# A change to a kernel

A Trainium2 kernel in raw Bass for eight cores. Each change is traced through the code before it is run; then its result is given, and at the end why.

## The inputs

From the reference program:

~~~python
kernel_name = 'mk_sandwich_d1_jaxref_2048_db4f90'
def setup_inputs(seed: int = 0):
    np.random.seed(seed)
    _w = jnp.asarray
    def _L0_attn_setup():
        import jax, jax.numpy as jnp
        import numpy as np
        N_HEADS = 32
        N_KV_HEADS = 8
        ROPE_THETA = 10000.0
        def _rope(x):
            B, S, H, D = x.shape
            inv_freq = 1.0 / ROPE_THETA ** (jnp.arange(0, D, 2, dtype=jnp.float32) / D)
            ang = jnp.arange(S, dtype=jnp.float32)[:, None] * inv_freq[None, :]
            cos = jnp.cos(ang)[None, :, None, :].astype(x.dtype)
            sin = jnp.sin(ang)[None, :, None, :].astype(x.dtype)
            x1 = x[..., 0::2]
            x2 = x[..., 1::2]
            r1 = x1 * cos - x2 * sin
            r2 = x1 * sin + x2 * cos
            return jnp.stack([r1, r2], axis=-1).reshape(B, S, H, D)
        key = jax.random.key(seed)
        ks = jax.random.split(key, 5)
        dim, kv_dim = (2048, 512)
        B, S = (2, 1024)
        s = 0.02
        return {'x': jax.random.normal(ks[0], (B, S, dim), dtype=jnp.float32), 'wq': jax.random.normal(ks[1], (dim, dim), dtype=jnp.float32) * s, 'wk': jax.random.normal(ks[2], (dim, kv_dim), dtype=jnp.float32) * s, 'wv': jax.random.normal(ks[3], (dim, kv_dim), dtype=jnp.float32) * s, 'wo': jax.random.normal(ks[4], (dim, dim), dtype=jnp.float32) * s}
    _L0_attn_in = _L0_attn_setup()
    def _L0_ffn_setup():
        import jax, jax.numpy as jnp
        import numpy as np
        @jax.custom_vjp
        def ste_sign(x):
            return jnp.sign(x)
        def _ste_fwd(x):
            return (jnp.sign(x), None)
        def _ste_bwd(_, g):
            return (g,)
        ste_sign.defvjp(_ste_fwd, _ste_bwd)
        D_MODEL = 2048
        D_HIDDEN = 8192
        key = jax.random.key(seed)
        k_x, k_up, k_dn = jax.random.split(key, 3)
        x = jax.random.normal(k_x, (2, 2048, D_MODEL), dtype=jnp.float32)
        up_weight = jax.random.normal(k_up, (D_HIDDEN, D_MODEL), dtype=jnp.float32) * 0.02
        down_weight = jax.random.normal(k_dn, (D_MODEL, D_HIDDEN), dtype=jnp.float32) * 0.02
        up_scale = jnp.ones((D_HIDDEN,), dtype=jnp.float32)
        down_scale = jnp.ones((D_MODEL,), dtype=jnp.float32)
        output_scale = jnp.ones((1,), dtype=jnp.float32)
        return {'x': x, 'up_weight': up_weight, 'down_weight': down_weight, 'up_scale': up_scale, 'down_scale': down_scale, 'output_scale': output_scale}
    _L0_ffn_in = _L0_ffn_setup()
    _d = {
        "L0_attn_x": _L0_attn_in["x"],
        "L0_attn_wq": _L0_attn_in["wq"],
        "L0_attn_wk": _L0_attn_in["wk"],
        "L0_attn_wv": _L0_attn_in["wv"],
        "L0_attn_wo": _L0_attn_in["wo"],
        "L0_ffn_up_weight": _L0_ffn_in["up_weight"],
        "L0_ffn_down_weight": _L0_ffn_in["down_weight"],
        "L0_ffn_up_scale": _L0_ffn_in["up_scale"],
        "L0_ffn_down_scale": _L0_ffn_in["down_scale"],
        "L0_ffn_output_scale": _L0_ffn_in["output_scale"],
    }
    _x0 = _d["L0_attn_x"]
    _d["L0_attn_x"] = jax.random.normal(jax.random.fold_in(jax.random.key(seed), 1), (2, 4096, 2048), dtype=_x0.dtype)
    del _x0
    return _d
~~~

## The kernel

This version passes the check below. Parts that the changes do not touch are left out, as marked.

~~~python
import numpy as np
from contextlib import ExitStack
import concourse.bass as bass
import concourse.mybir as mybir
from concourse.bass_utils import run_bass_kernel_spmd
F32 = mybir.dt.float32
BF16 = mybir.dt.bfloat16
FP8 = mybir.dt.float8e4
AF = mybir.ActivationFunctionType
ALU = mybir.AluOpType
PAIRS = [(8 * pp + j, 8 * pp + 4 + j) for pp in range(4) for j in range(4)]
ORDER = (2, 3, 4, 5, 6, 7, 0, 1)
KEYS = [4 * g + i for g in (0, 2, 3, 4, 5, 6, 7, 1) for i in range(4)]
# ... lines 14 to 66 stand in the diff
    x = nc.dram_tensor("x", [4096, 2048], F32, kind="ExternalInput")
    wq = nc.dram_tensor("wq", [2048, 2048], F32, kind="ExternalInput")
    wk = nc.dram_tensor("wk", [512, 2048], F32, kind="ExternalInput")
    wv = nc.dram_tensor("wv", [256, 4096], F32, kind="ExternalInput")
    wo = nc.dram_tensor("wo", [512, 8192], F32, kind="ExternalInput")
    upw = nc.dram_tensor("upw", [4096, 4096], F32, kind="ExternalInput")
    dnw = nc.dram_tensor("dnw", [4096, 4096], F32, kind="ExternalInput")
    ups = nc.dram_tensor("ups", [128, 64], F32, kind="ExternalInput")
    dns = nc.dram_tensor("dns", [1, 2048], F32, kind="ExternalInput")
    outsc = nc.dram_tensor("outsc", [1, 1], F32, kind="ExternalInput")
    tabs = nc.dram_tensor("tabs", [1024, 1024], F32, kind="ExternalInput")
    ident = nc.dram_tensor("ident", [128, 128], F32, kind="ExternalInput")
    out = nc.dram_tensor("out", [1024, 2048], F32, kind="ExternalOutput")
    xr2sp = nc.dram_tensor("xr2sp", [1024, 2048], F32, kind="Internal")
    xnsp = nc.dram_tensor("xnsp", [1024, 8192], BF16, kind="Internal")
    scr_up = nc.dram_tensor("scr_up", [4096, 4096], FP8, kind="Internal")
    scr_dn = nc.dram_tensor("scr_dn", [4096, 4096], FP8, kind="Internal")
    g = ExitStack()
    BASE = 16512
    def at(name, kb, n, dt):
        return nc.alloc_sbuf_tensor_at(name, [128, n], dt, offset=BASE + int(kb * 1024))
    KT = at("KT", 0, 4 * 4096, BF16)
    VT = at("VT", 32, 4 * 4096, BF16)
    QA = at("QA", 64, 16 * 512, BF16)
    xnT0 = at("xnT0", 80, 16 * 512, BF16)
    R1 = at("R1", 96, 16 * 512, BF16)
# ... lines 93 to 99 stand in the diff
    ups_sb = at("ups_sb", 200.5, 64, F32)
# ... lines 101 to 108 stand in the diff
    junk = [at("junk0", 73, 2048, BF16), at("junk1", 172, 2048, BF16)]
# ... lines 110 to 136 stand in the diff
    def hid(hc):
        t, o = ((hidt[0], hc) if hc < 32 else (hidt[1], hc - 32) if hc < 40
                else (hidt[2], hc - 40) if hc < 48 else (hidt[3], hc - 48))
        return t[:, o * 512:(o + 1) * 512]
    def fbank(c):
        if c >= FIRST_UB:
# ... lines 143 to 156 stand in the diff
             "dnr", "c_dns", "dsc", "nv3", "ln3", "rs3", "o1", "o2",
             "xo0", "xo1", "xo2", "xo3", "so")
    S = {}
    for n in names:
        S[n] = g.enter_context(nc.semaphore(n))
    rope_no = {}
    for j, gr in enumerate(ORDER):
        for pp in range(2):
            rope_no["k", pp, gr] = len(rope_no) + 1
    for ch in CH:
        if ch[0] in "kq":
            rope_no[ch] = len(rope_no) + 1
    q_order = [ch for ch in CH if ch[0] == "q"]
    reload = []
    for gr, behind in ((7, ("v", 1, 1)), (2, ("v", 6, 1)), (3, ("v", 7, 1)), (4, ("v", 2, 1)),
                       (5, ("v", 3, 1)), (3, ("k", 3, 5)), (2, ("k", 3, 4)), (7, ("k", 3, 3)),
                       (6, ("k", 3, 2)), (1, ("k", 3, 7))):
# ... lines 174 to 176 left out
    for i, (gr, behind) in enumerate(reload):
# ... lines 178 to 182 left out
    for prior, ch in zip(users, users[1:]):
        if prior[2] != ch[2]:
            retab.append((ch[2], prior))
        tab_no[ch] = 4 + len(retab)
    for pi in range(16):
        tab_no["q", 1, pi] = 4 + len(retab)
    def sync_prog(e):
        e.dma_start(out=ups_sb[:], in_=ups[:]).then_inc(S["c_sm"], 16)
        e.dma_start(out=os_sb[:], in_=outsc.ap().to_broadcast([128, 1])).then_inc(S["c_sm"], 16)
        for i in range(32):
            gr, j = ORDER[i // 4], i // 4
            if i >= 4:
                e.wait_ge(S["nrm"], i - 3)
            e.dma_start(out=xb[i % 4][:], in_=x[gr * 512 + (i % 4) * 128:gr * 512 + (i % 4 + 1) * 128, :]
                        ).then_inc(S["xl%d" % (i % 4)], 16)
# ... lines 198 to 206 stand in the diff
                        e.wait_ge(S["spl1"], 16 * 4)
# ... lines 208 to 240 stand in the diff
                up_load(e, k)
        for k in range(32):
# ... lines 243 to 248 left out
        for k in range(8):
            e.dma_start(out=dnr[k][:], in_=scr_dn[(24 + k) * 128:(25 + k) * 128, :]
# ... lines 251 to 253 left out
    def table(e, j):
        if j >= 2:
            e.wait_ge(S["ro"], 2 * (j - 1))
        e.dma_start(out=tab[j % 2][:], in_=tabs[ORDER[j] * 128:(ORDER[j] + 1) * 128, :]
                    ).then_inc(S["tb%d" % (j % 2)], 16)
    def up_load(e, k):
        q = k % 32
        if k < 4:
            e.wait_ge(S["fdone"], NO["w", 3, 3] + 1)
        else:
            e.wait_ge(S["fdone"], NO["u", (k - 4) // 32, 2 * ((k - 4) % 32) + 1] + 1)
        if k < 32:
            e.wait_ge(S["f0s0"], 16 * (q + 1))
            e.wait_ge(S["f0s1"], 16 * (q + 1))
        e.dma_start(out=upb[k % 4][:], in_=scr_up[q * 128:(q + 1) * 128, :]
                    ).then_inc(S["up%d" % (k % 4)], 16)
# ... lines 270 to 276 stand in the diff
            r = k - 4
            if r % 8 == 7:
# ... lines 279 to 281 left out
        e.dma_start(out=dnb[k % 4][:], in_=scr_dn[q * 128:(q + 1) * 128, :]
                    ).then_inc(S["dn%d" % (k % 4)], 16)
    def gpsimd_prog(e):
        e.dma_start(out=id_bf[:], in_=ident[:]).then_inc(S["c_id"], 16)
# ... lines 286 to 290 left out
        for j, gr in enumerate(ORDER):
            if gr:
                e.wait_ge(S["tpE"], 8 * (j + 1))
                e.dma_start(out=xnsp[gr * 128:(gr + 1) * 128, :], in_=xnT(gr)[:]
                            ).then_inc(S["spl%d" % (gr % 2)], 16)
# ... lines 296 to 301 left out
            if j == 4:
                e.dma_start(out=wk_sb[3][:], in_=wk[384:512, :]).then_inc(S["w_k23"], 16)
# ... lines 304 to 340 stand in the diff
        pi = qi % 16
        e.dma_start(out=wq_sb[qi % 2][:], in_=wq[pi * 128:(pi + 1) * 128, :]
                    ).then_inc(S["wq%d" % (qi % 2)], 16)
    def f0_load(e, i):
        w = upw if i < 64 else dnw
        q, hf = (i % 64) // 2, i % 2
        if i >= 2:
            e.wait_ge(S["fb"], i - 1)
        e.dma_start(out=f0i[hf][:], in_=w[q * 128:(q + 1) * 128, hf * 2048:(hf + 1) * 2048]
                    ).then_inc(S["f0l%d" % hf], 16)
    def tensor_prog(e):
        def transposes(i):
            e.wait_ge(S["nrm"], i + 1)
            for h in range(2):
                if i >= 1:
                    e.wait_ge(S["tpE"], 2 * (i - 1) + h + 1)
                dst = bank(h).bitcast(BF16)
# ... lines 358 to 361 left out
        def v_tile(i):
            gr = ORDER[i // 4]
# ... lines 364 to 373 left out
        def k_group(j, pp):
            gr = ORDER[j]
# ... lines 376 to 381 left out
            for dc in range(16):
                m = e.matmul(bank(2 + i % 2), wk_sb[pp][:, dc * 128:(dc + 1) * 128],
                             xnT(gr)[:, dc * 512:(dc + 1) * 512], start=(dc == 0), stop=(dc == 15))
            m.then_inc(S["kmm"], 1)
        def fill(c, k):
            kind, a, b = CH[c]
            dst = bank(fbank(c))
            if k == 0:
                if FIRST_TB <= c < FIRST_TB + 4:
# ... lines 391 to 398 stand in the diff
                    if (a - 1, b) in have:
                        e.wait_ge(S["r%d" % (b % 2)], 16 * have[a - 1, b])
                m = e.matmul(dst, wk_sb[a][:, k * 128:(k + 1) * 128], xnT(b)[:, k * 512:(k + 1) * 512],
                             start=(k == 0), stop=(k == 15))
                end = k == 15
            elif kind == "v":
                if k == 0:
                    e.wait_ge(S["w_v23"], 16)
                half, tl = k // 8, 2 * b + k // 8
                for dc in range(2 * (k % 8), 2 * (k % 8) + 2):
                    m = e.matmul(dst[:, half * 256:(half + 1) * 256],
                                 xnT(a)[:, dc * 512 + tl * 128:dc * 512 + (tl + 1) * 128],
                                 wv_sb[1][:, dc * 256:(dc + 1) * 256],
                                 start=(dc == 0), stop=(dc == 15))
                end = k == 15
            elif kind == "q":
                qi = 16 * a + b
                if k == 0:
                    e.wait_ge(S["wq%d" % (qi % 2)], 16 * (qi // 2 + 1))
                    if a == 1 and b == 0:
                        e.wait_ge(S["r1"], 16 * have[2, 1])
                src = R1 if a else xnT0
                m = e.matmul(dst, wq_sb[qi % 2][:, k * 128:(k + 1) * 128], src[:, k * 512:(k + 1) * 512],
                             start=(k == 0), stop=(k == 15))
# ... lines 423 to 447 stand in the diff
                             xn2T[:, k * 512:(k + 1) * 512], start=(k == 0), stop=(k == 15))
                end = k == 15
            if end:
                m.then_inc(S["fdone"], 1)
        def score(m):
            u, s = m // 32, m % 32
            kc, pi = KEYS[s], u % 16
            pp, qt = pi // 4, (QB if u >= 16 else QA)
            if s == 0:
# ... lines 457 to 463 stand in the diff
                             KT[r:r + 64, pp * 4096 + kc * 128:pp * 4096 + (kc + 1) * 128],
                             qt[r:r + 64, pi * 512:(pi + 1) * 512], start=True, stop=True)
            t.then_inc(S["sc"], 1)
# ... lines 467 to 492 stand in the diff
            transposes(i)
# ... lines 494 to 499 left out
        for k in range(16):
            fill(0, k)
        v_tile(31)
        k_group(7, 0)
# ... lines 504 to 521 stand in the diff
        for half in range(2):
            for dq in range(4):
                bk = 4 * ((dq + half) % 2)
                if half == 1 and dq == 3:
                    e.wait_ge(S["dnr"], 16 * 8)
                    for tl in range(4):
                        e.wait_ge(S["dev"], 16 + 4 + tl + 1)
                        for hc in range(64):
                            m = e.matmul(bank(bk + tl), hid(hc)[:, tl * 128:(tl + 1) * 128],
                                         dnr[hc // 8][:, (hc % 8) * 512:(hc % 8 + 1) * 512],
                                         start=(hc == 0), stop=(hc == 63))
                        m.then_inc(S["dd"], 1)
                    continue
                if half == 0 and dq == 0:
# ... lines 536 to 542 stand in the diff
                    L = 32 * half + 8 * dq + k
                    e.wait_ge(S["dn%d" % (L % 4)], 16 * (L // 4 + 1))
                    for hh in range(8):
                        hc = 8 * k + hh
                        for tl in range(4):
                            if hc == 0 and (dq >= 2 or (half == 1 and dq == 0)):
                                e.wait_ge(S["dev"], 16 * half + 4 * (dq - 2) + tl + 1)
                            m = e.matmul(bank(bk + tl), hid(hc)[:, tl * 128:(tl + 1) * 128],
                                         dnb[L % 4][:, hh * 512:(hh + 1) * 512],
                                         start=(hc == 0), stop=(hc == 63))
                            if hc == 63:
# ... lines 554 to 561 stand in the diff
                        fill(c, k)
    def scalar_prog(e):
        def rstd(dst, tmp, var, scale, ln, rs, k):
            e.activation(tmp, var, AF.Ln, bias=epsb[:], scale=scale).then_inc(ln, 1)
            e.wait_ge(ln, k + 1)
            e.activation(dst, tmp, AF.Exp, scale=-0.5).then_inc(rs, 1)
# ... lines 568 to 600 left out
        e.wait_ge(S["kmm"], 16)
# ... lines 602 to 620 stand in the diff
                rstd_1(4 + i)
# ... lines 622 to 626 left out
        e.wait_ge(S["fev"], FIRST_UB)
        e.wait_ge(S["xst"], 16 * 8)
        for tl in range(2):
            xo_load(e, tl)
        for tl in range(4):
# ... lines 632 to 635 left out
        for tl in range(4, 6):
            xo_load(e, tl)
        e.wait_ge(S["fdone"], NCH)
        for tl in range(6, 8):
            xo_load(e, tl)
        for tl in range(4, 8):
            rstd_3(tl)
            out_store(e, tl)
    def xo_load(e, tl):
        if tl >= 2 and tl < 6:
            e.wait_ge(S["o2"], tl - 1)
        e.dma_start(out=xo[tl][:], in_=xr2sp[tl * 128:(tl + 1) * 128, :]
                    ).then_inc(S["xo%d" % (tl if tl < 2 else tl % 2 if tl < 6 else tl - 4)], 16)
# ... lines 649 to 651 left out
    def vector_prog(e):
        rc = [0]
# ... lines 654 to 660 stand in the diff
            e.tensor_tensor(t[:, 512:1024], t[:, 512:1024], tab[tb][:, 512:1024],
                            ALU.mult).then_inc(S["rp"], 1)
            e.wait_ge(S["rp"], k + 1)
            e.tensor_tensor(dst, t[:, 0:512], t[:, 512:1024], ALU.add).then_inc(S["ro"], 1)
# ... lines 665 to 676 left out
        def evac_t(i):
            j, gr, tl = i // 4, ORDER[i // 4], i % 4
# ... lines 679 to 693 left out
        def rope_k(i):
            j, pp = i // 2, i % 2
            gr = ORDER[j]
# ... lines 697 to 701 left out
        def evac(c):
            kind, a, b = CH[c]
            src = bank(fbank(c))
            e.wait_ge(S["fdone"], c + 1)
# ... lines 706 to 710 left out
            elif kind == "q":
                if a:
                    e.wait_ge(S["tb1"], 16 * tab_no["q", 1, b])
                rope(src, a, (QB if a else QA)[:, b * 512:(b + 1) * 512], S["fev"], c + 1)
            elif kind == "v":
                kc = 4 * a + 2 * b
                for p in range(2):
                    t = e.tensor_copy(
                        VT[:, (2 + p) * 4096 + kc * 128:(2 + p) * 4096 + (kc + 2) * 128
                           ].rearrange("p (t c) -> p t c", c=128),
                        src.rearrange("p (t a c) -> p t a c", a=2, c=128)[:, :, p, :])
                t.then_inc(S["fev"], 1)
            elif kind == "w":
                s, tl = a % 4, 4 * (a // 4) + b
                o = (b * 4 + s) * 6
# ... lines 726 to 743 stand in the diff
            e.wait_ge(S["swp"], u + 1)
# ... lines 745 to 755 stand in the diff
            e.wait_ge(S["f0l%d" % hf], 16 * (i // 2 + 1))
            e.tensor_scalar(f0i[hf][:], f0i[hf][:], -TINY, TINY, ALU.max, ALU.min).then_inc(S["fa"], 1)
            e.wait_ge(S["fa"], i + 1)
            if i >= 2:
                e.wait_ge(S["f0s%d" % hf], 16 * (i // 2))
            e.tensor_scalar(f0o[hf][:], f0i[hf][:], HUGE, None, ALU.mult, saturate=False
                            ).then_inc(S["fb"], 1)
        def mean_1(tl):
            o, b = (tl % 4) * 4, (tl % 4) * 24
            e.wait_ge(S["fev"], NO["w", 4 * (tl // 4) + 3, tl % 4] + 1)
            e.bn_aggr(agg[:, o:o + 2], bns[:, b:b + 24]).then_inc(S["nvA"], 1)
# ... lines 767 to 771 left out
        def stats_2(tl, h):
            e.wait_ge(S["xr2"], tl + 1)
            for s in range(2 * h, 2 * h + 2):
                o = 96 + ((tl % 4) * 4 + s) * 6
                t = e.bn_stats(bns[:, o:o + 6], y1[tl][:, s * 512:(s + 1) * 512])
            t.then_inc(S["bn2"], 1)
            if h == 1:
                o, b = 16 + (tl % 4) * 4, 96 + (tl % 4) * 24
                e.wait_ge(S["bn2"], 2 * tl + 2)
                e.bn_aggr(agg[:, o:o + 2], bns[:, b:b + 24]).then_inc(S["nv2"], 1)
        def norm_2(tl):
            o = 16 + (tl % 4) * 4
# ... lines 784 to 791 stand in the diff
                            ALU.subtract, ALU.mult).then_inc(S["xn2"], 1)
        def evac_d(i):
            half, dq, tl = i // 16, (i % 16) // 4, i % 4
            bk = 4 * ((dq + half) % 2) + tl
            y = yd[4 * half + tl][:, dq * 512:(dq + 1) * 512]
            o = 192 + (tl * 4 + dq) * 6
            e.wait_ge(S["dd"], i + 1)
            e.tensor_tensor(y, bank(bk), dnsb[:, dq * 512:(dq + 1) * 512], ALU.mult).then_inc(S["dev"], 1)
            e.wait_ge(S["dev"], i + 1)
            e.bn_stats(bns[:, o:o + 6], y).then_inc(S["bnA"], 1)
        def mean_3(tl):
            o, b = 32 + (tl % 4) * 4, 192 + (tl % 4) * 24
            e.wait_ge(S["bnA"], 16 * (tl // 4) + 12 + tl % 4 + 1)
            e.bn_aggr(agg[:, o:o + 2], bns[:, b:b + 24]).then_inc(S["nv3"], 1)
# ... lines 806 to 810 left out
        def add_3(tl):
            slot, cnt = (tl, 1) if tl < 2 else (tl % 2, tl // 2 + 1) if tl < 6 else (tl - 4, 1)
            e.wait_ge(S["o1"], tl + 1)
            e.wait_ge(S["xo%d" % slot], 16 * cnt)
            e.tensor_tensor(yd[tl][:], yd[tl][:], xo[tl][:], ALU.add).then_inc(S["o2"], 1)
        e.memset(epsb[:], 1e-5).then_inc(S["memset"], 1)
        e.memset(ones[:], 1.0).then_inc(S["memset"], 1)
# ... lines 818 to 831 left out
        evac(0)
# ... lines 833 to 869 stand in the diff
                mean_1(4 + i)
            if 1 <= i <= 4:
                tl = 3 + i
                centre(tl)
                e.wait_ge(S["xaB"], 16 * i)
                e.wait_ge(S["z"], tl + 1)
                e.tensor_tensor(y1[tl][:], y1[tl][:], xa[2][:], ALU.add).then_inc(S["xr2"], 1)
                stats_2(tl, 0)
                stats_2(tl, 1)
# ... lines 879 to 902 left out
        for tl in range(4):
# ... lines 904 to 929 left out
def make_in_maps(L0_attn_x, L0_attn_wq, L0_attn_wk, L0_attn_wv, L0_attn_wo,
# ... lines 931 to 936 left out
    wo = np.asarray(L0_attn_wo)[cols, :].reshape(16, 128, 4, 512).transpose(2, 1, 0, 3)
# ... lines 938 to 955 left out
        in_maps.append(dict(shared, x=np.ascontiguousarray(xr), tabs=_tables(qc)))
# ... lines 957 to 966 left out
~~~

## The check

Each version is built for the chip and then run in the instruction-level simulator with its race detector on. The run must end, and the outputs must be finite and agree with the reference within bounds. A version can fail by a data race, a semaphore race, a deadlock, NaN or inf, wrong values, a read of memory that it has not written, or a refusal by the build. The simulator fills memory that was never written with NaN and refuses most reads of bytes that still belong to an earlier tile.

## Change 1, to the kernel above

~~~diff
--- before.py
+++ after.py
@@ -14,53 +14,56 @@
 PASS1 = (1, 0, 6, 7, 2, 3, 4, 5)
 PASS2 = (0, 5, 4, 3, 2, 7, 6, 1)
 STEPS = 1024
-RING = 6
+WINDOWS = 128
+RING = 11
 TINY = 2.0 ** -126
 HUGE = 2.0 ** 126
 SWAP = [i ^ 1 for i in range(32)]
 def plan():
     chains = [("q", 0, 0)]
+    room = [[] for _ in range(WINDOWS)]
+    when = {}
+    def put(ch, w):
+        room[w].append(len(chains))
+        when[ch] = w
+        chains.append(ch)
+    w = 0
     for j, gr in enumerate(PASS1):
-        chains += [("q", 0, j + 1), ("k", 2, gr), ("v", gr, 0), ("v", gr, 1)]
+        for ch in (("q", 0, j + 1), ("k", 2, gr), ("v", gr, 0), ("v", gr, 1)):
+            put(ch, w)
+            w += 1
     for j, gr in enumerate(PASS2):
-        chains.append(("k", 3, gr))
+        put(("k", 3, gr), w)
+        w += 1
         if j < 7:
-            chains.append(("q", 0, 9 + j))
-    chains += [("q", 1, pi) for pi in range(16)]
-    chains += [("w", s, tl) for s in range(4) for tl in range(4)]
-    chains += [("t", tl, b) for tl in range(4) for b in range(4)]
-    chains += [("u", 0, hc) for hc in range(64)]
-    work = [[] for _ in range(STEPS)]
-    done = [[] for _ in range(STEPS)]
-    when = {chains[0]: -1}
-    c, k = 1, 0
-    for n in range(STEPS):
-        room = 0 if n % 2 or (n >= 256 and n % 32 == 0) else 4
-        while room and c < len(chains):
-            kind, a, b = chains[c]
-            if k == 0:
-                if kind == "w" and n < 526:
-                    break
-                if kind == "t" and n < when["w", 3, a] + 17:
-                    break
-                if kind == "u" and b == 0 and n < when["t", 3, 3] + 4:
-                    break
-            work[n].append((c, k))
-            k += 1
-            room -= 1
-            if k == (1 if kind == "t" else 16):
-                done[n].append(c)
-                when[chains[c]] = n
-                c, k = c + 1, 0
-    rest = c if k == 0 else c + 1
-    tail = [] if k == 0 else [(c, i) for i in range(k, 16)]
+            put(("q", 0, 9 + j), w)
+            w += 1
+    for pi in range(16):
+        put(("q", 1, pi), w + (1 if pi == 15 else 0))
+        w += 1
+    w = 66
+    for s in range(4):
+        for tl in range(4):
+            put(("w", s, tl), w)
+            w += 1
+    for tl in range(4):
+        for b in range(2):
+            put(("t", tl, b), when["w", 3, tl] + 4)
+    w = when["t", 3, 1] + 1
+    for hc in range(64):
+        if w < WINDOWS:
+            put(("u", 0, hc), w)
+        else:
+            chains.append(("u", 0, hc))
+        w += 1
+    rest = 1 + sum(len(r) for r in room)
     chains += [("w", 4 + s, tl) for s in range(4) for tl in range(4)]
-    chains += [("t", 4 + tl, b) for tl in range(4) for b in range(4)]
+    chains += [("t", 4 + tl, b) for tl in range(4) for b in range(2)]
     chains += [("u", 1, hc) for hc in range(64)]
-    return chains, work, done, when, tail, rest
+    return chains, room, when, rest
 def build_nc():
     nc = bass.Bass("TRN2", target_bir_lowering=False)
-    CH, WORK, DONE, WHEN, TAIL, REST = plan()
+    CH, ROOM, WHEN, REST = plan()
     NO = {ch: c for c, ch in enumerate(CH)}
     NCH = len(CH)
     FIRST_TB, FIRST_UB = NO["t", 4, 0], NO["u", 1, 0]
@@ -93,7 +96,7 @@
     R0 = at("R0", 112, 16 * 512, BF16)
     QB = at("QB", 112, 16 * 512, BF16)
     tab = [at("tab0", 176, 1024, F32), at("tab1", 180, 1024, F32)]
-    rt = [at("rt0", 184, 1024, F32), at("rt1", 188, 1024, F32)]
+    rt = at("rt", 184, 1024, F32)
     wq_sb = [at("wq0", 192, 2048, BF16), at("wq1", 196, 2048, BF16)]
     id_bf = at("id_bf", 200, 128, BF16)
     ones = at("ones", 200.25, 128, BF16)
@@ -101,8 +104,8 @@
     epsb = at("epsb", 200.75, 1, F32)
     os_sb = at("os_sb", 200.8125, 1, F32)
     st = at("st", 201, 64, F32)
-    bns = at("bns", 201.5, 3 * 4 * 4 * 6, F32)
-    agg = at("agg", 203, 64, F32)
+    bns = at("bns", 201.25, 3 * 4 * 4 * 6, F32)
+    agg = at("agg", 202.5, 64, F32)
     xb = [at("xb0", 16, 2048, F32), at("xb1", 24, 2048, F32),
           at("xb2", 48, 2048, F32), at("xb3", 56, 2048, F32)]
     xn = [at("xn0", 65, 2048, BF16), at("xn1", 69, 2048, BF16)]
@@ -110,27 +113,27 @@
     wk_sb = [at("wk0", 128, 2048, BF16), at("wk1", 132, 2048, BF16),
              at("wk2", 144, 2048, BF16), at("wk3", 148, 2048, BF16)]
     wv_sb = [at("wv01", 136, 4096, BF16), at("wv23", 152, 4096, BF16)]
-    ex = at("ex", 128, RING * 1024, BF16)
+    ex = [at("ex%d" % i, o, 1024, BF16)
+          for i, o in enumerate((128, 130, 132, 134, 136, 138, 174, 188, 190, 203.25, 205.25))]
     pvs = at("pvs", 140, 512, F32)
     sms = at("sms", 142, 512, F32)
     f0i = [at("f0i0", 160, 2048, BF16), at("f0i1", 164, 2048, BF16)]
     f0o = [at("f0o0", 168, 2048, FP8), at("f0o1", 170, 2048, FP8)]
     swp = at("swp", 172, 512, F32)
-    rcp = at("rcp", 174, 512, F32)
-    pan = [at("pan0", 144, 8192, BF16), at("pan1", 184, 8192, BF16),
-           at("pan2", 8, 8192, BF16), at("pan3", 40, 8192, BF16)]
+    pan = [[at("pan%d%d" % (i, h), o, 4096, BF16) for h, o in enumerate(two)]
+           for i, two in enumerate(((144, 152), (176, 192), (8, 16), (40, 48)))]
     y1 = [at("y1_%d" % i, o, 2048, F32) for i, o in enumerate((80, 88, 96, 104, 128, 136, 160, 168))]
-    xa = [at("xa0", 176, 2048, F32), at("xa1", 32, 2048, F32), at("xaB", 176, 2048, F32)]
-    xn2 = [at("xn2_%d" % i, o, 2048, BF16) for i, o in enumerate((0, 4, 0, 4, 16, 20, 128, 132))]
+    xa = [at("xa0", 0, 2048, F32), at("xa1", 32, 2048, F32), at("xaB", 184, 2048, F32)]
+    xn2 = [at("xn2_%d" % i, o, 2048, BF16) for i, o in enumerate((184, 184, 184, 184, 16, 20, 128, 132))]
     xn2T = at("xn2T", 144, 16 * 512, BF16)
-    upb = [at("upb%d" % i, 184 + 4 * i, 4096, FP8) for i in range(4)]
+    upb = [at("upb%d" % i, o, 4096, FP8) for i, o in enumerate((176, 180, 192, 196))]
     hidt = [at("hid_a", 80, 32 * 512, BF16), at("hid_b", 0, 8 * 512, BF16),
             at("hid_c", 32, 8 * 512, BF16), at("hid_d", 64, 16 * 512, BF16)]
     dnb = [at("dnb%d" % i, o, 4096, FP8) for i, o in enumerate((24, 28, 56, 60))]
     dnsb = at("dnsb", 8, 2048, F32)
     yd = [at("yd%d" % i, o, 2048, F32) for i, o in enumerate((40, 48, 112, 120, 128, 136, 160, 168))]
     dnr = [at("dnr%d" % i, o, 4096, FP8) for i, o in enumerate((40, 44, 48, 52, 112, 116, 120, 124))]
-    xo = [at("xo%d" % i, o, 2048, F32) for i, o in enumerate((176, 16, 176, 16, 176, 16, 184, 192))]
+    xo = [at("xo%d" % i, o, 2048, F32) for i, o in enumerate((184, 16, 184, 16, 184, 16, 176, 192))]
     P = g.enter_context(nc.psum_tensor("P", [128, 4096], F32))
     def bank(b):
         return P[:, b * 512:(b + 1) * 512]
@@ -143,14 +146,16 @@
             return (c - FIRST_UB) % 4
         if c >= FIRST_TB:
             return (c - FIRST_TB) % 4
-        return 6 + c % 2
+        if c >= REST:
+            return 4 + c % 2
+        return 7
     def xnT(gr):
         return xnT0 if gr == 0 else (R1 if gr % 2 else R0)
     names = ("c_id", "c_sm", "memset", "w_v01", "w_k01", "w_k23", "w_v23",
              "xl0", "xl1", "xl2", "xl3", "mn", "sq", "nv", "ln", "rs", "nrm", "tpT", "tpE",
              "kmm", "kfr", "vmm", "vv", "spl0", "spl1", "tb0", "tb1", "rp", "ro",
              "wq0", "wq1", "r0", "r1", "sc", "ex", "pv", "sm", "pvev", "smev", "swp", "sum",
-             "rcp", "ao", "fdone", "fev", "fa", "fb", "f0l0", "f0l1", "f0s0", "f0s1",
+             "iv", "ao", "fdone", "fev", "fa", "fb", "f0l0", "f0l1", "f0s0", "f0s1",
              "wo0", "wo1", "bnA", "nvA", "lnA", "rsA", "z", "xa0", "xa1", "xaB", "xr2", "xst",
              "bn2", "nv2", "ln2", "rs2", "xn2",
              "up0", "up1", "up2", "up3", "dn0", "dn1", "dn2", "dn3", "dnf", "dd", "dev",
@@ -198,9 +203,14 @@
             if i % 4 == 1 and i >= 5:
                 table(e, j - 1)
         table(e, 7)
-        for n in range(STEPS):
+        for w in range(WINDOWS):
+            scr = scr_up if w < 64 else scr_dn
+            q, hf = (w % 64) // 2, w % 2
+            e.wait_ge(S["fb"], w + 1)
+            e.dma_start(out=scr[q * 128:(q + 1) * 128, hf * 2048:(hf + 1) * 2048],
+                        in_=f0o[hf][:]).then_inc(S["f0s%d" % hf], 16)
             for k, (gr, behind) in enumerate(reload):
-                if WHEN[behind] == n:
+                if WHEN[behind] == w:
                     e.wait_ge(S["fdone"], NO[behind] + 1)
                     if k == 0:
                         e.wait_ge(S["spl0"], 16 * 3)
@@ -208,33 +218,24 @@
                     e.dma_start(out=xnT(gr)[:], in_=xnsp[gr * 128:(gr + 1) * 128, :]
                                 ).then_inc(S["r%d" % (gr % 2)], 16)
             for gr, prior in retab:
-                if WHEN[prior] + 1 == n:
+                if WHEN[prior] == w:
                     e.wait_ge(S["ro"], rope_no[prior])
                     e.dma_start(out=tab[1][:], in_=tabs[gr * 128:(gr + 1) * 128, :]
                                 ).then_inc(S["tb1"], 16)
-            if n % 8 == 6:
-                i = n // 8
-                scr = scr_up if i < 64 else scr_dn
-                q, hf = (i % 64) // 2, i % 2
-                e.wait_ge(S["fb"], i + 1)
-                e.dma_start(out=scr[q * 128:(q + 1) * 128, hf * 2048:(hf + 1) * 2048],
-                            in_=f0o[hf][:]).then_inc(S["f0s%d" % hf], 16)
             for tl in range(4):
-                if n == WHEN["w", 3, tl] - 12 + 14 * (tl % 2):
-                    if tl == 0:
-                        e.wait_ge(S["ro"], rope_no["q", 1, 15])
-                    elif tl == 1:
-                        e.wait_ge(S["sm"], 16 * 20)
+                if w == max(80, WHEN["w", 3, tl] + 1):
+                    if tl < 2:
+                        e.wait_ge(S["sm"], 4 * 20)
                     else:
                         e.wait_ge(S["xr2"], tl - 1)
                     e.dma_start(out=xa[tl % 2][:], in_=x[tl * 128:(tl + 1) * 128, :]
                                 ).then_inc(S["xa%d" % (tl % 2)], 16)
-                if n == WHEN["w", 3, tl] + 9:
+                if w == WHEN["w", 3, tl] + 3:
                     e.wait_ge(S["xr2"], tl + 1)
                     e.dma_start(out=xr2sp[tl * 128:(tl + 1) * 128, :], in_=y1[tl][:]
                                 ).then_inc(S["xst"], 16)
             for k in range(32):
-                if n == (WHEN["w", 3, 3] + 2 + k if k < 4 else WHEN.get(("u", 0, 2 * (k - 4) + 1), -1)):
+                if w == (WHEN["w", 3, 3] + 2 if k < 4 else WHEN.get(("u", 0, 2 * (k - 4) + 1), -1)):
                     up_load(e, k)
         for k in range(32):
             if k >= 4 and ("u", 0, 2 * (k - 4) + 1) not in WHEN:
@@ -270,7 +271,7 @@
     def dn_load(e, k):
         q = k % 32
         if k == 0:
-            e.wait_ge(S["sm"], 16 * 32)
+            e.wait_ge(S["sm"], 4 * 32)
             e.wait_ge(S["f0s0"], 16 * 64)
             e.wait_ge(S["f0s1"], 16 * 64)
         if k >= 4:
@@ -304,37 +305,39 @@
         f0_load(e, 0)
         f0_load(e, 1)
         wq_load(e, 2)
-        for n in range(STEPS):
+        for w in range(WINDOWS):
+            if w + 2 < WINDOWS:
+                f0_load(e, w + 2)
             for qi in range(3, 32):
-                if WHEN[q_order[qi - 2]] == n:
+                if WHEN.get(q_order[qi - 2], -1) == w:
                     wq_load(e, qi)
-            if n % 8 == 6 and n // 8 + 2 < 128:
-                f0_load(e, n // 8 + 2)
-            if n == WHEN["k", 3, 1] + 1:
+            if w == WHEN["k", 3, 1] + 1:
                 e.wait_ge(S["fdone"], NO["k", 3, 1] + 1)
-                e.dma_start(out=pan[0][:], in_=wo[0:128, :]).then_inc(S["wo0"], 16)
-            if n == WHEN["q", 1, 15] + 2:
+                wo_load(e, 0, 0)
+            if w == WHEN["q", 1, 15]:
                 e.wait_ge(S["ro"], rope_no["q", 1, 15])
-                e.dma_start(out=pan[1][:], in_=wo[128:256, :]).then_inc(S["wo1"], 16)
+                wo_load(e, 1, 1)
             for s in range(2):
-                if n == WHEN["w", s, 3] + 1:
+                if w == WHEN["w", s, 3]:
                     e.wait_ge(S["fdone"], NO["w", s, 3] + 1)
-                    e.dma_start(out=pan[s][:], in_=wo[(2 + s) * 128:(3 + s) * 128, :]
-                                ).then_inc(S["wo%d" % s], 16)
+                    wo_load(e, s, 2 + s)
             for tl in range(4):
-                if n == WHEN["w", 3, tl] + 5:
+                if w == WHEN["w", 3, tl] + 2:
                     e.wait_ge(S["z"], tl + 1)
                     e.wait_ge(S["xa%d" % (tl % 2)], 16 * (tl // 2 + 1))
                     e.tensor_tensor(y1[tl][:], y1[tl][:], xa[tl % 2][:], ALU.add).then_inc(S["xr2"], 1)
-        e.wait_ge(S["sm"], 16 * 32)
-        e.dma_start(out=pan[2][:], in_=wo[0:128, :]).then_inc(S["wo0"], 16)
-        e.dma_start(out=pan[3][:], in_=wo[128:256, :]).then_inc(S["wo1"], 16)
+        e.wait_ge(S["sm"], 4 * 32)
+        wo_load(e, 2, 0)
+        wo_load(e, 3, 1)
         for s in range(2):
             e.wait_ge(S["fdone"], NO["w", 4 + s, 3] + 1)
-            e.dma_start(out=pan[2 + s][:], in_=wo[(2 + s) * 128:(3 + s) * 128, :]
-                        ).then_inc(S["wo%d" % s], 16)
+            wo_load(e, 2 + s, 2 + s)
         e.wait_ge(S["fdone"], NO["w", 6, 3] + 1)
         e.dma_start(out=dnsb[:], in_=dns.ap().to_broadcast([128, 2048])).then_inc(S["c_dns"], 16)
+    def wo_load(e, slot, s):
+        for h in range(2):
+            e.dma_start(out=pan[slot][h][:], in_=wo[s * 128:(s + 1) * 128, h * 4096:(h + 1) * 4096]
+                        ).then_inc(S["wo%d" % (slot % 2)], 16)
     def wq_load(e, qi):
         if qi >= 2:
             e.wait_ge(S["fdone"], NO[q_order[qi - 2]] + 1)
@@ -391,8 +394,10 @@
                     e.wait_ge(S["dev"], 9 + c - FIRST_TB)
                 elif FIRST_TB + 4 <= c:
                     e.wait_ge(S["fev"], c - 3)
-                elif c >= 2:
+                elif c >= REST:
                     e.wait_ge(S["fev"], c - 1)
+                elif c >= 1:
+                    e.wait_ge(S["fev"], c)
             if kind == "k":
                 if k == 0:
                     e.wait_ge(S["w_k23"], 32)
@@ -423,25 +428,25 @@
                 end = k == 15
             elif kind == "w":
                 if k == 0:
-                    e.wait_ge(S["wo%d" % (a % 2)], 16 * (a // 2 + 1))
+                    e.wait_ge(S["wo%d" % (a % 2)], 32 * (a // 2 + 1))
                     if b == 0 and a % 4 == 0:
                         e.wait_ge(S["ao"], 16 * (a // 4 + 1))
                 src, pn = (QB, pan[2 + a % 2]) if a >= 4 else (QA, pan[a % 2])
                 m = e.matmul(dst, src[:, k * 512 + b * 128:k * 512 + (b + 1) * 128],
-                             pn[:, k * 512:(k + 1) * 512], start=(k == 0), stop=(k == 15))
+                             pn[k // 8][:, (k % 8) * 512:(k % 8 + 1) * 512], start=(k == 0), stop=(k == 15))
                 end = k == 15
             elif kind == "t":
                 e.wait_ge(S["xn2"], a + 1)
-                for j in range(4):
-                    dc = 4 * b + j
-                    m = e.matmul(dst[:, j * 128:(j + 1) * 128], xn2[a][:, dc * 128:(dc + 1) * 128],
-                                 id_bf[:], start=True, stop=True)
+                for j in range(8):
+                    dc = 8 * b + j
+                    m = e.transpose(dst.bitcast(BF16)[:, j * 128:(j + 1) * 128],
+                                    xn2[a][:, dc * 128:(dc + 1) * 128], id_bf[:])
                 end = True
             else:
                 L = 32 * a + b // 2
                 if k == 0:
                     if b == 0:
-                        e.wait_ge(S["fev"], NO["t", 4 * a + 3, 3] + 1)
+                        e.wait_ge(S["fev"], NO["t", 4 * a + 3, 1] + 1)
                     if b % 2 == 0:
                         e.wait_ge(S["up%d" % (L % 4)], 16 * (L // 4 + 1))
                 m = e.matmul(dst, upb[L % 4][:, (b % 2) * 2048 + k * 128:(b % 2) * 2048 + (k + 1) * 128],
@@ -457,7 +462,7 @@
                 e.wait_ge(S["ro"], rope_no["q", u // 16, pi])
             if s % 4 == 0 and pi % 4 == 0 and u < 16:
                 e.wait_ge(S["ro"], rope_no["k", pp, kc // 4])
-            b = (m % 2) * 1024
+            b = (m % 3) * 1024
             for h in range(2):
                 r = 64 * h
                 t = e.matmul(P[:, b + h * 512:b + (h + 1) * 512],
@@ -467,26 +472,36 @@
         def values(n):
             u, s = n // 32, n % 32
             pp = (u % 16) // 4
-            if s == 1 and u >= 1:
+            if s == 0 and u >= 1:
                 e.wait_ge(S["pvev"], u)
-            if s % 4 == 1 and u == 8:
+            if u == 8:
                 e.wait_ge(S["fev"], NO["v", KEYS[s] // 4, 1] + 1)
-            for m in (n - 1, n):
+            for m in range(n, n + 4):
                 kc = KEYS[m % 32]
                 for h in range(2):
-                    t = e.matmul(P[64 * h:64 * h + 64, 2048:2560],
+                    t = e.matmul(P[64 * h:64 * h + 64, 3072:3584],
                                  VT[:, pp * 4096 + kc * 128 + 64 * h:pp * 4096 + kc * 128 + 64 * h + 64],
-                                 ex[:, (m % RING) * 1024 + h * 512:(m % RING) * 1024 + (h + 1) * 512],
+                                 ex[m % RING][:, h * 512:(h + 1) * 512],
                                  start=(m % 32 == 0), stop=(m % 32 == 31))
             t.then_inc(S["pv"], 1)
-            if s == 1 and u >= 1:
-                e.wait_ge(S["smev"], u)
-            for i in range(4):
-                m, h = n - 1 + i % 2, i // 2
-                t = e.matmul(P[32 * i:32 * i + 32, 2560:3072], ones[:, 32 * i:32 * i + 32],
-                             ex[:, (m % RING) * 1024 + h * 512:(m % RING) * 1024 + (h + 1) * 512],
-                             start=(s == 1), stop=(s == 31))
+        def sums(w):
+            e.wait_ge(S["fev"], 1 + sum(len(ROOM[v]) for v in range(w + 1)))
+            for m in range(8 * w, 8 * w + 8, 2):
+                for i in range(4):
+                    t = e.matmul(P[32 * i:32 * i + 32, 3584:4096], ones[:, 32 * i:32 * i + 32],
+                                 ex[(m + i % 2) % RING][:, (i // 2) * 512:(i // 2 + 1) * 512],
+                                 start=(m % 8 == 0), stop=(m % 8 == 6))
             t.then_inc(S["sm"], 1)
+        def behind(w, half):
+            for c in ROOM[w]:
+                if half == 0 and c == ROOM[w][0] and w >= 1:
+                    e.wait_ge(S["smev"], w)
+                if CH[c][0] == "t":
+                    if CH[c][2] == half:
+                        fill(c, 0)
+                else:
+                    for k in range(8 * half, 8 * half + 8):
+                        fill(c, k)
         e.wait_ge(S["c_id"], 16)
         e.wait_ge(S["memset"], 2)
         for i in range(32):
@@ -504,18 +519,23 @@
         k_group(7, 1)
         e.wait_ge(S["kfr"], 16)
         e.wait_ge(S["vv"], 32)
-        score(0)
-        score(1)
-        for n in range(STEPS):
-            e.wait_ge(S["ex"], n + 1)
-            if n + 2 < STEPS:
-                score(n + 2)
-            if n % 2 == 1:
-                values(n)
-            for c, k in WORK[n]:
-                fill(c, k)
-        for c, k in TAIL:
-            fill(c, k)
+        for m in range(3):
+            score(m)
+        for p in range(STEPS // 2):
+            w, j = p // 4, p % 4
+            for m in (2 * p + 3, 2 * p + 4):
+                if m < STEPS:
+                    e.wait_ge(S["ex"], m - 2)
+                    score(m)
+            if j % 2 == 0:
+                behind(w, j // 2)
+            else:
+                e.wait_ge(S["ex"], 2 * p + 2)
+                values(2 * p - 2)
+            if j == 3:
+                if not ROOM[w]:
+                    e.wait_ge(S["smev"], w)
+                sums(w)
         for c in range(REST, FIRST_TB):
             for k in range(16):
                 fill(c, k)
@@ -536,7 +556,7 @@
                     e.wait_ge(S["fev"], FIRST_TB)
                 if half == 0 and dq == 1:
                     e.wait_ge(S["pvev"], 32)
-                    e.wait_ge(S["smev"], 32)
+                    e.wait_ge(S["smev"], WINDOWS)
                 if half == 1 and dq <= 1:
                     e.wait_ge(S["fev"], NCH)
                 for k in range(8):
@@ -554,8 +574,8 @@
                                 m.then_inc(S["dd"], 1)
                         if k < 7 and hh == 7:
                             m.then_inc(S["dnf"], 1)
-                        if half == 0 and dq == 3 and hc % 4 == 3:
-                            fill(FIRST_TB + hc // 4, 0)
+                        if half == 0 and dq == 3 and hc % 8 == 7:
+                            fill(FIRST_TB + hc // 8, 0)
             if half == 0:
                 for c in range(FIRST_UB, NCH):
                     for k in range(16):
@@ -602,19 +622,19 @@
         for n in range(STEPS):
             e.wait_ge(S["sc"], n + 1)
             if n >= RING:
-                e.wait_ge(S["sm"], (n - RING) // 2 + 1)
-            e.activation(ex[:, (n % RING) * 1024:(n % RING + 1) * 1024],
-                         P[:, (n % 2) * 1024:(n % 2 + 1) * 1024], AF.Exp,
+                e.wait_ge(S["sm"], (n - RING) // 8 + 1)
+            e.activation(ex[n % RING][:], P[:, (n % 3) * 1024:(n % 3 + 1) * 1024], AF.Exp,
                          bias=-20.0, scale=0.125).then_inc(S["ex"], 1)
             for tl in range(4):
-                if n == WHEN["w", 3, tl] + 3:
+                if n == 8 * (WHEN["w", 3, tl] + 1) + 3:
                     rstd_1(tl)
-                if n == WHEN["w", 3, tl] + 13:
+                if n == 8 * (WHEN["w", 3, tl] + 3) + 3:
                     rstd_2(tl)
         for i in range(5):
             if i < 4:
                 if i == 0:
                     e.wait_ge(S["xn2"], 4)
+                    e.wait_ge(S["sm"], WINDOWS)
                 else:
                     e.wait_ge(S["xr2"], 4 + i)
                 e.dma_start(out=xa[2][:], in_=x[(4 + i) * 128:(5 + i) * 128, :]).then_inc(S["xaB"], 16)
@@ -654,7 +674,9 @@
         def rope(src, tb, dst, free, free_count):
             k = rc[0]
             rc[0] += 1
-            t = rt[k % 2]
+            t = rt
+            if k >= 1:
+                e.wait_ge(S["ro"], k)
             e.tensor_tensor(t[:, 0:512], src, tab[tb][:, 0:512], ALU.mult)
             e.stream_shuffle(t[:, 512:1024], src, SWAP).then_inc(free, 1)
             e.wait_ge(free, free_count)
@@ -726,18 +748,27 @@
                 e.bn_stats(bns[:, o:o + 6], src)
                 e.tensor_copy(y1[tl][:, s * 512:(s + 1) * 512], src).then_inc(S["fev"], 1)
             elif kind == "t":
-                e.tensor_copy(bass.AP(xn2T, 4 * b * 512 + (a % 4) * 128, [[16 * 512, 128], [512, 4], [1, 128]]),
-                              src.rearrange("p (c t) -> p c t", t=128)).then_inc(S["fev"], 1)
+                e.tensor_copy(bass.AP(xn2T, 8 * b * 512 + (a % 4) * 128, [[16 * 512, 128], [512, 8], [1, 128]]),
+                              src.bitcast(BF16).rearrange("p (c t) -> p c t", t=128)).then_inc(S["fev"], 1)
             else:
                 e.tensor_scalar(hid(b), src, ups_sb[:, b:b + 1], 0.0, ALU.mult, ALU.max
                                 ).then_inc(S["fev"], 1)
         def take(u):
-            e.wait_ge(S["pv"], 16 * (u + 1))
-            e.tensor_copy(pvs[:], bank(4)).then_inc(S["pvev"], 1)
-            e.wait_ge(S["sm"], 16 * (u + 1))
-            e.tensor_copy(sms[:], bank(5)).then_inc(S["smev"], 1)
+            e.wait_ge(S["pv"], 8 * (u + 1))
+            if u >= 1:
+                e.wait_ge(S["ao"], u)
+            e.tensor_copy(pvs[:], bank(6)).then_inc(S["pvev"], 1)
+        def take_sums(w):
+            e.wait_ge(S["sm"], w + 1)
+            if w % 4 == 0:
+                if w >= 1:
+                    e.wait_ge(S["sum"], w // 4)
+                e.tensor_copy(sms[:], bank(7)).then_inc(S["smev"], 1)
+            else:
+                e.wait_ge(S["smev"], w)
+                e.tensor_tensor(sms[:], sms[:], bank(7), ALU.add).then_inc(S["smev"], 1)
         def add_sums(u):
-            e.wait_ge(S["smev"], u + 1)
+            e.wait_ge(S["smev"], 4 * u + 4)
             for i in range(4):
                 t = e.tensor_copy(swp[32 * i:32 * i + 32, :], sms[32 * (i ^ 1):32 * (i ^ 1) + 32, :])
             t.then_inc(S["swp"], 1)
@@ -745,11 +776,11 @@
             e.tensor_tensor(swp[:], swp[:], sms[:], ALU.add).then_inc(S["sum"], 1)
         def invert(u, h):
             e.wait_ge(S["sum"], u + 1)
-            e.reciprocal(rcp[:, h * 256:(h + 1) * 256], swp[:, h * 256:(h + 1) * 256]).then_inc(S["rcp"], 1)
+            e.reciprocal(swp[:, h * 256:(h + 1) * 256], swp[:, h * 256:(h + 1) * 256]).then_inc(S["iv"], 1)
         def scale(u):
             pi = u % 16
-            e.wait_ge(S["rcp"], 2 * u + 2)
-            e.tensor_tensor((QB if u >= 16 else QA)[:, pi * 512:(pi + 1) * 512], pvs[:], rcp[:],
+            e.wait_ge(S["iv"], 2 * u + 2)
+            e.tensor_tensor((QB if u >= 16 else QA)[:, pi * 512:(pi + 1) * 512], pvs[:], swp[:],
                             ALU.mult).then_inc(S["ao"], 1)
         def sign(i):
             hf = i % 2
@@ -784,8 +815,8 @@
             e.wait_ge(S["rs2"], tl + 1)
             if tl == 0:
                 e.wait_ge(S["sc"], 32 * 20)
-            if tl in (2, 3):
-                e.wait_ge(S["fdone"], NO["t", tl - 2, 3] + 1)
+            if tl in (1, 2, 3):
+                e.wait_ge(S["fdone"], NO["t", tl - 1, 1] + 1)
             if tl >= 6:
                 e.wait_ge(S["xst"], 16 * 5)
             e.tensor_scalar(xn2[tl][:], y1[tl][:], agg[:, o:o + 1], agg[:, o + 3:o + 4],
@@ -833,37 +864,42 @@
         rope_k(14)
         rope_k(15)
         e.wait_ge(S["c_sm"], 32)
-        for n in range(STEPS):
-            u, s = n // 32 - 1, n % 32
+        for w in range(WINDOWS):
+            u, wi = w // 4 - 1, w % 4
+            if wi == 0 and u >= 0:
+                take(u)
+            if w >= 1:
+                take_sums(w - 1)
+            sign(w)
             if u >= 0:
-                if s == 0:
-                    take(u)
-                elif s == 1:
+                if wi == 0:
                     add_sums(u)
-                elif s in (2, 4):
-                    invert(u, s // 2 - 1)
-                elif s == 6:
+                if wi == 1:
+                    invert(u, 0)
+                if wi == (1 if u == 15 else 2):
+                    invert(u, 1)
+                if wi == (1 if u == 15 else 3):
                     scale(u)
-            for c in DONE[n]:
+            for c in ROOM[w]:
                 evac(c)
             for tl in range(4):
                 b = WHEN["w", 3, tl]
-                if n == b:
+                if w == b:
                     mean_1(tl)
-                if n == b + 4:
+                if w == b + 1:
                     centre(tl)
-                if n in (b + 9, b + 10):
-                    stats_2(tl, n - b - 9)
-                if n == b + 14:
+                if w == b + 2:
+                    stats_2(tl, 0)
+                    stats_2(tl, 1)
+                if w == b + 3:
                     norm_2(tl)
-            if n % 8 == 5:
-                sign(n // 8)
         take(31)
+        take_sums(WINDOWS - 1)
         add_sums(31)
         invert(31, 0)
         invert(31, 1)
         scale(31)
-        for c in range(REST - (1 if TAIL else 0), FIRST_TB):
+        for c in range(REST, FIRST_TB):
             evac(c)
         for i in range(6):
             if i < 4:
~~~

### Trace

1. Hunks in order.
 - `plan` now fills 128 windows (`room`, `when`) instead of 1024 steps. RING goes 6 to 11, and chains "t" go from 16 to 8 per half.
 - SBUF: one `rt`. `bns`, `agg`, `ex` (11 tiles), `pan` (halves), `xa0`, `xaB`, `xn2`, `upb` and `xo` move. `rcp` is gone.
 - `fbank`: bank 7 in windows, banks 4 and 5 from REST on. Semaphore `iv` replaces `rcp`.
 - sync and gpsimd programs run per window, with `wo_load` in halves.
 - tensor: scores in three bank pairs, `values` by four into bank 6, `sums` by eight into bank 7, `behind`, and bf16 `transpose` for "t".
 - scalar: ring wait by `sm`, and new positions for rstd.
 - vector: rope waits `ro`; `take`, `take_sums`, in-place invert; window loop.

2. Plan by hand. PASS1 fills windows 0..31 and PASS2 32..46. q1 takes 47..61, with pi=15 in 63, so 62, 64 and 65 are empty. "w" takes 66..81, so `when["w",3,tl]` = 78+tl. "t" takes 82..85, two each, and "u" 86..127, which is 42 chains; 22 follow later. Every chain index rises with its window, so `1 + sum(len(ROOM[v]))` is exactly the `fev` count after window w.

3. Does anything overlap in SBUF? Top: ex10 ends at 16512 + 207.25*1024 = 16512 + 212224 = 228736 bytes. The active size is 229376, so 640 bytes remain. `st` ends at 201.25, where `bns` starts; `bns` is 1152 bytes and ends at 202.375. `agg` is 202.5..202.75 and ex9 starts at 203.25. ex0..5 fill 128..140, up to `pvs`. ex6 is 174..176, after `swp` at 172..174. ex7 and ex8 are 188..192, between `rt` (184..188) and `wq0` (192). No live overlap in the attention phase. ex6 shares bytes with the old `junk1`, whose writers are left out.

4. The ex ring. Scalar at n waits `sm >= (n-11)//8 + 1`. For n=11 that is 1: window 0 is summed. For n=18 it is still 1, and slot 7 belongs to window 0. For n=1023 it is 127, and step 1012 is in window 126. `values` for those steps stand before `sums` on PE, and matmuls complete in program order (the Trainium skill, TensorE page), so `sm` covers both readers. Can it starve? `sums(w)` needs ex to 8w+8; n=8w+7 needs sm ≥ (8w-4)//8+1 = w, which is the previous window. No cycle.

5. Score banks. `b = (m % 3) * 1024` gives banks 0-1, 2-3 and 4-5. `e.wait_ge(S["ex"], m - 2)` means that step m-3, the previous user of the pair, is read. `score(2)` into banks 4-5 follows the `kfr` and `vv` waits. `values(2p-2)` at p=1 covers 0..3 after ex ≥ 4; at p=511 it covers 1020..1023 after ex ≥ 1024.

6. Bank 7 is shared by chains and sums. Could a start flag clear an open group?
 - `behind(w,0)` waits `smev >= w`, so window w-1's sums are copied.
 - `sums(w)` waits for every chain of w to be evacuated.
 - An empty window takes `if not ROOM[w]: e.wait_ge(S["smev"], w)`.
 - Two chains share a window only for "t", and those go one per half, the second behind `fev >= c`.
 - In `sums`, each quadrant i holds one group: start at m=8w, then 8w+2, +4, +6, with `i % 2` picking the parity.
 All eight steps are counted once, and zero regions are per quadrant.

7. Sum arithmetic on vector. `take_sums(4u)` copies after `sum >= u`; the next three add after `smev`. `add_sums(u)` waits 4u+4, which `take_sums(4u+3)` at the start of window 4u+4 supplies. `swp` is inverted in place in halves. `scale` waits `iv >= 2u+2`. `take(u+1)` waits `ao >= u+1`, so neither `pvs` nor `swp` is overwritten early. For u=15 everything is done in window 65, so ao reaches 16 before the "w" fill of window 66.

8. Chain users. Unit j+1 needs q at window 4j and starts at 4j+4. q(0,9) in 33 serves window 36. k3 ends in 46 and unit 12 starts in 48, with its first score issued in 47. `wq_load(qi)` is issued in the window of qi-2. QB over R0 is first written in 47, after k(3,6) in 44. Reloads and `retab` are issued after `fdone` and `ro` of the window in question, at least one window before use.

9. `wo_load` adds 32 per panel; the wait is `32 * (a // 2 + 1)`. pan1 lies at 176..184 and 192..200 (tab, wq), loaded after `ro` of q(1,15). pan0 comes after k(3,1). pan2 and pan3 come after `sm >= 128`. `upb` on the same bytes waits for w(3,3).

10. First-half residual, as a deadlock question. Scalar n=635 rstd_1(0) needs mean_1 of vector window 78. Tensor's window 78 needs no ex beyond that point. `centre(0)` is in 79. `xa0` at 0..8 is over KT pp0, loaded after `sm >= 80`, so units through 19 are finished; `xa1` over VT pp0 likewise. gpsimd at w=80 first does `f0_load(82)`, which needs `sign(80)`; that stands before `stats_2(0)` in vector window 80. n=651 runs rstd_2(0) and rstd_1(2), both fed from window 80. norm_2(0) is in 81 and t(0) in 82. The chain repeats for tl=3: n=675, norm in 84, t in 85. No cycle.

11. xn2_0..3 are one slot at 184. norm_2(1) waits `fdone` of t(0,1), which was evacuated earlier in the same vector window 82. xaB covers 184..192, over xn2[3], ex7 and ex8: `xn2 >= 4` alone would not cover the transposes, but the added `e.wait_ge(S["sm"], WINDOWS)` comes after window 85 on PE. xo0 on the same bytes waits `xst` 128, after the last xaB add.

12. "t" operands: bf16 input, identity and output. 8*128 bf16 = 2048 bytes, one bank, with unit step and even count, the form in which the PSUM page says each element lands at its own address. The evacuation AP has 8 chunks with offset 8*b*512. The second half issues at `hc % 8 == 7`, so 8 fills, on banks 0..3 behind `dev` and `fev`. The vector lines that evacuate these are left out.

13. Tail. Banks 4 and 5 from REST follow ex ≥ 1024, and c-2 is covered by `fev >= c-1`. Banks 6 and 7 in dq=1 wait `pvev` 32 and `smev` 128. `rope` with one `rt` waits `ro >= k`, one count per rope.

14. Weighing. No fault found. The riskiest new accesses are the xaB load over xn2[3] and the ex tiles, closed by the `sm` 128 wait, and bank 7's sharing, closed by `fev` before `sums` and `smev` before `behind`. What remains is in unseen lines: the second-half "t" evacuation and `junk1`. The forecast is a pass.

Verdict before the run: it passes the check (chance of passing: 77 in 100).

### Result

The version passed the check. It also gave the right result on a Trainium2 chip.

## Why change 1 passed

A near version failed with a data race:

~~~text
RaceCondition: Single-core race (core 0)
READ(ex8_85) without proper synchronization with prior op WRITE(xaB_113) that updates xaB to 16, but this READ only waited on xaB >= 0. The prior op is SDMA packets on HWDGE queue of Activation (qActDynamicHW) engines 0,1,2,3,4,5,6,7,8,9,10,11,12,13,14,15 (#0 on engine 0).
Prior Instruction I-20443 : ACT DMACopy out=[dt.float32@xaB_113_set:[[2048, 128], [1, 2048]]] in=[dt.float32@x_set+1048576:[[2048, 128], [1, 2048]]] queue=qActDynamicHW mode=Copy oob_is_err=True cce_op=AluOpType.bypass single_packet=False ant_dge_precooked=True  update:S[xaB]+=16
[cut]
~~~

From that version to this one:

~~~diff
--- before.py
+++ after.py
@@ -635,4 +635,5 @@
                 if i == 0:
                     e.wait_ge(S["xn2"], 4)
+                    e.wait_ge(S["sm"], WINDOWS)
                 else:
                     e.wait_ge(S["xr2"], 4 + i)
~~~

The change moves xaB to 184..192 KiB, over `ex[7]` (188) and `ex[8]` (190). Step 1020 is the last to use slot 8 (1020 = 92·11 + 8) and 1019 the last for slot 7. TensorE reads both in `values(1020)` or `values(1016)` and again in `sums(127)`. The Activation queue issues the first xaB load after its last exponential, behind `e.wait_ge(S["xn2"], 4)`. That count is met in vector window 84, so it says nothing about window 127.

The added `e.wait_ge(S["sm"], WINDOWS)` waits for the increment on the last matmul of `sums(127)`. Matmuls complete in program order (skill page), so earlier reads of both slots are finished too.

The near version lacks only that line. Its message names a DMA into xaB and a read of ex8. The source offset 1048576 = 512·2048 is the i = 0 load, so the line in question guards exactly this DMA. Code and message decide the case. In the kernel before the change, `ex` lay at 128..140 KiB and xaB at 176..184, so the pair shared no bytes.

The trace in hindsight. The forecast was right. Step 11 decided it: it names xaB over xn2[3], ex7 and ex8, says that `xn2 >= 4` alone would not do, and closes on the `sm` wait. The recounts agree: 640 spare bytes, 42 and 22 "u" chains, `sm` 127 at n = 1023, rstd at 635, 651 and 675. Step 8's table reloads rest partly on left-out lines, as do step 3's `junk1` writers and step 12's second-half evacuation. The pass settles these for the simulator, and the chip run gave the right result.

To carry over. When a buffer filled by DMA is moved over ring slots, find the last step that uses each overlapped slot and check that the load waits for the last TensorE reader of it, not only for an older count that guards another tenant of the same bytes.
